# A change to a kernel

A Trainium2 kernel in Tile. Each change is traced through the code before it is run; then its result is given, and at the end why.

## The inputs

From the reference program:

~~~python
kernel_name = 'mk_conv_preact_d1_conv_nchw256_8b64b0'
def setup_inputs(seed: int = 0):
    np.random.seed(seed)
    _w = jnp.asarray
    def _rec_inputs():
        import jax
        import jax.numpy as jnp
        _gk = jax.random.key(seed)
        x = 7.22e-05 + 1 * jax.random.normal(jax.random.fold_in(_gk, 1), (32, 256, 32, 32), jnp.float32)
        return x
    x = _rec_inputs()
    def _L0_conv_setup():
        import jax, jax.numpy as jnp
        import numpy as np
        N_HEADS = 8
        EMBED_C = 256
        OUT_C = 256
        MASK_CENTER = True
        def _to_multihead(t):
            B, C, S = t.shape
            return jnp.transpose(t.reshape(B, N_HEADS, C // N_HEADS, S), (0, 1, 3, 2))
        key = jax.random.key(seed)
        ks = jax.random.split(key, 5)
        B, C, H, W = (32, 256, 32, 32)
        x = jax.random.normal(ks[0], (B, C, H, W), dtype=jnp.float32)
        s = 1.0 / np.sqrt(C)
        q_w = jax.random.normal(ks[1], (EMBED_C, C), dtype=jnp.float32) * s
        q_b = jax.random.normal(ks[2], (EMBED_C,), dtype=jnp.float32) * s
        kv_w = jax.random.normal(ks[3], (EMBED_C + OUT_C, C), dtype=jnp.float32) * s
        kv_b = jax.random.normal(ks[4], (EMBED_C + OUT_C,), dtype=jnp.float32) * s
        return {'x': x, 'q_w': q_w, 'q_b': q_b, 'kv_w': kv_w, 'kv_b': kv_b}
    _L0_conv_all = _L0_conv_setup()
    _L0_conv_in = {k: v for k, v in _L0_conv_all.items() if k in ('q_w', 'q_b', 'kv_w', 'kv_b', )}
    del _L0_conv_all
    return {
        "x": x,
        "L0_conv_q_w": _L0_conv_in["q_w"],
        "L0_conv_q_b": _L0_conv_in["q_b"],
        "L0_conv_kv_w": _L0_conv_in["kv_w"],
        "L0_conv_kv_b": _L0_conv_in["kv_b"],
    }
~~~

## The kernel

This version passes the check below. Parts that the changes do not touch are left out, as marked.

~~~python
import math
from contextlib import ExitStack
import concourse.bass as bass
import concourse.tile as tile
from concourse import mybir
from concourse.masks import make_identity
from concourse._compat import with_exitstack
F32 = mybir.dt.float32
I32 = mybir.dt.int32
AF = mybir.ActivationFunctionType
ALU = mybir.AluOpType
AX = mybir.AxisListType
ENG = mybir.EngineType
PSUM = bass.MemoryType.PSUM
P = 128
HD = 32
CPG = 8
HALF = 512
MASKED = -10000.0
LOWEST = -1.0e30
SUM_MIN = 1.0e-20
SUM_MAX = 1.0e20
HALFBANK = HALF // 2
SHORT = 3 * P
ROW = 64
KEYS = 64
@with_exitstack
def tile_norm_attention_residual(
    ctx: ExitStack,
    tc: tile.TileContext,
    x: bass.AP,
    q_w: bass.AP,
    q_b: bass.AP,
    kv_w: bass.AP,
    kv_b: bass.AP,
    out: bass.AP,
):
    nc = tc.nc
    B, C, H, W = x.shape
    S = H * W
    NG = C // P
    NB = S // P
    NH = S // HALF
    BPH = HALF // P
    SCALE = 1.0 / math.sqrt(HD)
    const = ctx.enter_context(tc.tile_pool(name="const", bufs=1))
    x_in = x.rearrange("b (g p) h w -> b p g (h w)", p=P)
    x_out = out.rearrange("b (g p) h w -> b p g (h w)", p=P)
    ident = const.tile([P, P], F32, name="ident")
    make_identity(nc, ident)
    ones = const.tile([P, 1], F32, name="ones")
    nc.gpsimd.memset(ones, 1.0)
    power = const.tile([P, NG], F32, name="power")
    nc.gpsimd.memset(power, -0.5)
    pick = const.tile([P, HD], F32, name="pick")
    nc.gpsimd.memset(pick, 1.0)
    avg = const.tile([P, P // CPG, CPG], F32, name="avg")
    nc.gpsimd.memset(avg, 1.0 / CPG)
    nc.gpsimd.affine_select(
        out=avg, in_=avg, pattern=[[-CPG, P // CPG], [0, CPG]],
        compare_op=ALU.is_ge, fill=0.0, base=0, channel_multiplier=1,
# ... lines 62 to 67 left out
    in_range = const.tile([P, ROW], F32, name="in_range")
    nc.gpsimd.memset(in_range, 1.0)
    inv_last = const.tile([P, 4, HALF // HD], F32, name="inv_last")
    place = const.tile([P, 1], mybir.dt.uint32, name="place")
    nc.gpsimd.iota(place, pattern=[[0, 1]], base=0, channel_multiplier=1)
    group_of = const.tile([P, 1], mybir.dt.uint32, name="group_of")
    nc.vector.tensor_scalar(group_of, place, 3, None, ALU.logical_shift_right)
    eps = const.tile([P, 1], F32, name="eps")
    nc.gpsimd.memset(eps, 1e-5)
    wT = const.tile([P, NG, 3 * C], F32, name="wT")
    qk_bias = const.tile([P, 2, NG], F32, name="qk_bias")
    v_bias_col = const.tile([P, NG], F32, name="v_bias_col")
    def unshifted():
        live = {}
        bank_free = [tc.alloc_semaphore(f"bank_free_{k}") for k in range(2)]
        begun = tc.alloc_semaphore("begun")
        xpool = tc.alloc_tile_pool(name="xpool", bufs=4)
        def load_part(b, g, cols):
            if (g, cols.start) == (0, 0):
                live["x", b] = xpool.tile([P, NG, S], F32, tag="x", name=f"x_{b}")
            nc.sync.dma_start(out=live["x", b][:, g, cols], in_=x_in[b, :, g, cols])
        def load(b):
            width = S if b else HALF
            for g in range(NG):
                for at in range(0, S, width):
                    load_part(b, g, slice(at, at + width))
        load(0)
        work = tc.alloc_tile_pool(name="work", bufs=2)
        qkpool = tc.alloc_tile_pool(name="qkpool", bufs=2)
        epool = tc.alloc_tile_pool(name="epool", bufs=3)
        small = tc.alloc_tile_pool(name="small", bufs=2)
        dram = tc.alloc_tile_pool(name="dram", bufs=2, space=bass.MemoryType.DRAM)
        ps_s = tc.alloc_tile_pool(name="ps_s", bufs=2, space=PSUM)
        ps_t = tc.alloc_tile_pool(name="ps_t", bufs=1, space=PSUM)
        ps_o = tc.alloc_tile_pool(name="ps_o", bufs=1, space=PSUM)
        pools = [xpool, work, qkpool, epool, small, dram, ps_s, ps_t, ps_o]
        def lone(name):
            return ps_o.tile([P, HALF], F32, tag="acc", name=name)
        def room(name):
            at = live.pop("room", None)
            if at is None:
                at = ps_s.tile([P, 2, HALF], F32, tag="sT", name=name)
                live["room"] = at
                return at[:, 0, :]
            return at[:, 1, :]
        def load_weights(junk):
            arrived = live["arrived"] = tc.alloc_semaphore("arrived")
            nc.scalar.activation(junk, live["x", 0][:, 0, HALF : HALF + 1], AF.Identity)
            nc.scalar.sem_inc(arrived, 1)
            nc.sync.wait_ge(arrived, 1)
            for n, w in enumerate((q_w, kv_w[0:C], kv_w[C : 2 * C])):
                live["wn", n] = epool.tile([P, 4, SHORT], F32, tag=f"eh{n}", bufs=1, name=f"wn_{n}")[:, :NG, :C]
                nc.sync.dma_start(out=live["wn", n], in_=w.rearrange("(o p) c -> p o c", p=P))
            nc.sync.dma_start(out=qk_bias[:, 0, :], in_=q_b.rearrange("(g p) -> p g", p=P))
            nc.sync.dma_start(out=qk_bias[:, 1, :], in_=kv_b[0:C].rearrange("(g p) -> p g", p=P))
            nc.sync.dma_start(out=v_bias_col, in_=kv_b[C : 2 * C].rearrange("(g p) -> p g", p=P))
        def turn_weights(n):
            wn = live["wn", n]
            pt = ps_s.tile([P, 2, HALF], F32, tag="sT", name=f"wt_{n}")
            for cc in range(NG):
                for o in range(NG):
                    nc.tensor.transpose(pt[:, cc, o * P : (o + 1) * P], wn[:, o, cc * P : (cc + 1) * P], ident)
            nc.scalar.copy(wT[:, :, n * C : (n + 1) * C], pt[:, :, :C])
        def keep_busy(n, width=P):
            pt = ps_s.tile([P, 2, HALF], F32, tag="sT", name="busy")
            for _ in range(n):
                nc.tensor.matmul(pt[:width, 0, :width], lhsT=ident[:, :width], rhs=ident[:, :width], start=True, stop=True)
        def product(out, lhsT, rhs, start=True, stop=True, more=1):
            for c in range(P // HD):
                part, n = slice(HD * c, HD * (c + 1)), more if c == 0 else 1
                width = rhs.shape[-1] // n
                for k in range(n):
                    cols = slice(k * width, (k + 1) * width)
                    nc.tensor.matmul(
                        out[part, cols], lhsT=lhsT[:, part], rhs=rhs[:, cols], start=start, stop=stop, skip_group_check=True
                    )
        def blocks(tokens, s, turned=False):
            of = tokens.rearrange("p (n t) -> p n t", t=P)[:, s::2, :]
            return of[:, :, ::-1] if turned else of
        def norm_channels(b, g):
            if g == 0:
                live["mv", b] = small.tile([P, NG, 2], F32, tag="mv", name=f"mv_{b}")
                live["st", b] = small.tile([P, NG, NH * 6], F32, tag="st", bufs=1, name=f"st_{b}")
            st = live["st", b][:, g, :].rearrange("p (c s) -> p c s", c=NH)
            for c in range(NH):
                nc.vector.bn_stats(st[:, c, :], live["x", b][:, g, c * HALF : (c + 1) * HALF])
            if b == 0:
                nc.vector.bn_aggr(live["mv", b][:, g, :], st)
        def norm_gather(b):
            n = NH * 6
            each = live["each", b] = dram.tile([P, NG * n], F32, tag="st", name=f"each_{b}")
            nc.sync.dma_start(out=each, in_=live.pop(("st", b)).rearrange("p g s -> p (g s)"))
        def norm_spread(b):
            n = NH * 6
            eight = small.tile([P, HALF], F32, tag="turned", bufs=1, name=f"eight_{b}")[:, : CPG * NG * n]
            live["eight", b] = eight.rearrange("p (c g s) -> p c g s", c=CPG, g=NG)
            nc.gpsimd.indirect_dma_start(
                eight, None, live["each", b].rearrange("(m c) s -> m (c s)", c=CPG),
                bass.IndirectOffsetOnAxis(ap=group_of[:, 0:1], axis=0),
            )
        def norm_groups(b):
            for g in range(NG):
                nc.vector.bn_aggr(live["mv", b][:, g, :], live["eight", b][:, :, g, :])
            mv = live["mv", b]
            live["minus_mean", b] = small.tile([P, NG], F32, tag="mean", name=f"mean_{b}")
            nc.vector.tensor_scalar(live["minus_mean", b], mv[:, :, 0], -1.0, None, ALU.mult)
            live["rstd", b] = small.tile([P, NG], F32, tag="rstd", name=f"rstd_{b}")
            nc.vector.tensor_scalar(live["rstd", b], mv[:, :, 1], 1e-5, None, ALU.add)
        def norm_mean(b):
            mv = live["mv", b]
            pm = lone(f"pm_{b}")
            product(pm[:, :NG], avg, mv[:, :, 0])
            live["dev", b] = small.tile([P, NG], F32, tag="dev", bufs=1, name=f"dev_{b}")
            nc.vector.tensor_sub(live["dev", b], mv[:, :, 0], pm[:, :NG])
            mean = small.tile([P, NG], F32, tag="mean", name=f"mean_{b}")
            nc.scalar.activation(mean, pm[:, :NG], AF.Identity, scale=-1.0)
            live["minus_mean", b] = mean
        def norm_deviation(b):
            mv, dev = live["mv", b], live["dev", b]
            nc.vector.tensor_mul(dev, dev, dev)
            nc.vector.tensor_add(dev, dev, mv[:, :, 1])
        def norm_variance(b):
            pv = lone(f"pv_{b}")
            product(pv[:, :NG], avg, live.pop(("dev", b)))
            rstd = small.tile([P, NG], F32, tag="rstd", name=f"rstd_{b}")
            live["rstd", b] = rstd
            nc.vector.tensor_scalar_add(rstd, pv[:, :NG], 1e-5)
        def norm_rstd(b):
            rstd = live["rstd", b]
            nc.gpsimd.tensor_tensor(rstd, rstd, power, ALU.pow)
            if b == 0:
                return
            live["shift", b] = small.tile([P, NG], F32, tag="shift", name=f"shift_{b}")
            nc.gpsimd.tensor_tensor(live["shift", b], live["minus_mean", b], rstd, ALU.mult)
        def norm_apply(b, hf, g, which=(0, 1)):
            if (g, which[0]) == (0, 0):
                live["xn", b, hf] = work.tile([P, NG, HALF], F32, tag="xn", bufs=2, name=f"xn_{b}_{hf}")
            xn, xt = live["xn", b, hf][:, g, :], live["x", b][:, g, hf * HALF : (hf + 1) * HALF]
            rstd = live["rstd", b][:, g : g + 1]
            for s in which:
                to, of = blocks(xn, s), blocks(xt, s, s == 1)
                if (b, hf, s) == (0, 0, 1):
                    nc.scalar.activation(to, live["less_mean"][:, g], AF.Identity, scale=rstd)
                elif b == 0:
                    nc.vector.tensor_scalar(to, of, live["minus_mean", b][:, g : g + 1], rstd, ALU.add, ALU.mult)
                else:
                    nc.scalar.activation(to, of, AF.Identity, bias=live["shift", b][:, g : g + 1], scale=rstd)
        def project_qk(b, g, n, hf, bank=room):
            key = ("qk"[n], b, g)
            if hf == 0:
                live[key] = qkpool.tile([P, S], F32, tag="qk"[n], name=f"{'qk'[n]}_{b}_{g}")
            cols = slice(hf * HALF, (hf + 1) * HALF)
            pp = bank(f"pp_{b}_{g}_{n}_{hf}")
            for cc in range(NG):
                product(
                    pp, wT[:, cc, n * C + g * P : n * C + (g + 1) * P], live["xn", b, hf][:, cc, :],
                    start=cc == 0, stop=cc == NG - 1, more=2 if (g, n, cc) == (0, 0, NG - 1) else 1,
                )
            nc.scalar.activation(
                live[key][:, cols], pp, AF.Identity, bias=qk_bias[:, n, g : g + 1], scale=(SCALE, 1.0)[n],
            )
        def project_v(b, n, bank=room):
            if n == 0:
                live["v", b] = work.tile([P, NB, C], F32, tag="v", name=f"v_{b}")
            pp = bank(f"ppv_{b}_{n}").rearrange("p (s c) -> p s c", c=C)
            hf, at = divmod(2 * n * P, HALF)
            for s in range(2):
                tokens = slice(at + s * P, at + (s + 1) * P)
                for cc in range(NG):
                    product(
                        pp[:, s, :], live["xn", b, hf][:, cc, tokens], wT[:, cc, 2 * C : 3 * C], start=cc == 0, stop=cc == NG - 1,
                    )
            nc.scalar.copy(live["v", b][:, 2 * n : 2 * n + 2, :], pp)
        def projections(b):
            def qk(n, g, hf, *bank):
                return lambda: project_qk(b, g, n, hf, *bank)
            def v(n, *bank):
                return lambda: project_v(b, n, *bank)
            early = [lone] if b == 0 else []
            return [
                qk(0, 0, 0, *early), qk(1, 0, 0), qk(0, 0, 1, *early), v(0), qk(1, 0, 1), qk(0, 1, 0, lone),
                qk(1, 1, 0), v(1), v(2), v(3), qk(0, 1, 1), qk(1, 1, 1, lone),
            ]
        def both(label, kb, first, width, at=0):
            return [(label, c, at, kb, first, width) for c in (0, KEYS)]
        def row(kb, blocks, more=()):
            return [
                ("o", 0, 0, kb + 1, (kb + 1) * P, KEYS), ("o", KEYS, 0, kb + 1, (kb + 1) * P, P),
                ("e", 0, KEYS, kb, kb * P, blocks * P),
                ("e", KEYS, P, kb, kb * P + KEYS, blocks * P - KEYS),
            ] + list(more)
        def pieces(i):
            kb, first, short, _, _ = VISITS[i]
            ops = {}
            for j in range(4):
                for label, c, at, k, q, width in short:
                    at += j * SHORT
                    while width:
# ... lines 266 to 268 left out
                        at, q, width = at + n, q + n, width - n
                for label, a, b in (("L", 0, HALF), ("La", 0, HALFBANK), ("Lb", HALFBANK, HALF)):
                    ops[j, label, None] = [(j, c, None, a, kb, first + a, b - a) for c in (0, KEYS)]
            return ops
        def program(i):
            named = pieces(i)
            order, waits = [], 0
            for word in VISITS[i][4].split():
                if word == "W":
                    order.append(waits)
                    waits += 1
                else:
                    j, label = int(word[0]), word[1:]
                    key = (j, label, None) if label[0] == "L" else (j, label[:-1], int(label[-1]))
                    order += named[key]
            raised = {}
            for n, op in enumerate(order):
                if isinstance(op, int) or op[2] is None:
                    continue
                later = [
                    m for m in range(n + 1, len(order))
                    if not isinstance(order[m], int) and order[m][2] == op[2] and order[m][0] != op[0]
                ]
# ... lines 292 to 300 left out
        def score(b, g, to, op):
            j, c, _, at, kb, first, width = op
            rows = slice(HD * j, HD * (j + 1))
            return nc.tensor.matmul(
                to[c : c + KEYS, at : at + width], lhsT=live["k", b, g][rows, kb * P + c : kb * P + c + KEYS],
                rhs=live["q", b, g][rows, first : first + width], start=True, stop=True, skip_group_check=True,
            )
        def select(to, of, odd):
            nc.gpsimd.affine_select(
                out=to, in_=of, pattern=[[0, 4], [(1, -1)[odd], P]], compare_op=ALU.is_gt, fill=0.0, base=0,
                channel_multiplier=(-1, 1)[odd],
            )
        def mask(b, g, i):
            e, eh = live["e", b, g, "L", i], live["e", b, g, "H", i]
            if i == 0:
                select(e[:, :, :P], e[:, :, :P], 0)
                nc.gpsimd.memset(e[0:1, :, 0:1], 1.0)
                select(eh[:, :, :P], eh[:, :, :P], 1)
            elif i < 4:
                square = epool.tile([P, 4, 2 * P], F32, tag="d", bufs=3, name=f"diagonal_{b}_{g}_{i}")
                live["e", b, g, "D", i] = square
                for s in range(2):
                    select(square[:, :, s * P : (s + 1) * P], eh[:, :, (1 - s) * KEYS : (3 - s) * KEYS], s)
        def scores(b, v):
            g, i = divmod(v, len(VISITS))
            name = f"{b}_{g}_{i}"
            _, _, short, sooner, _ = VISITS[i]
            order, ends, begin = PROGRAMS[i]
            wide = max(at + width for _, _, at, _, _, width in short)
            e = epool.tile([P, 4, HALF], F32, tag="e0" if i < 2 else "e", bufs=4 if i < 2 else 3, name=f"e_{name}")
            eh = epool.tile([P, 4, SHORT], F32, tag=f"eh{(b * N + v) % 3}", bufs=1, name=f"eh_{name}")
            heads = [sooner, [j for j in range(4) if j not in sooner]]
            banks = [ps_s.tile([P, 2, HALF], F32, tag="sT", name=f"sT_{name}_{a}") for a in range(2)]
            tri = ps_t.tile([P, 3 * HALF], F32, tag="tri", name=f"tri_{name}")
            long_of = {j: banks[a][:, n, :] for a in range(2) for n, j in enumerate(heads[a])}
            first, rest = [], []
            for n, op in enumerate(order):
                if isinstance(op, int):
                    live["free", op] = live.get(("free", op), 0) + list(ends.values()).count(op)
                    wait = nc.tensor.wait_ge(bank_free[op], live["free", op])
                    for ins in first:
                        tc.declare_no_dep(wait.ins, ins.ins, reason="the semaphore orders them")
                    continue
                ins = score(b, g, long_of[op[0]] if op[2] is None else tri, op)
                if n in ends:
                    ins.then_inc(bank_free[ends[n]], 1)
                if op[2] is not None:
                    if n < begin:
                        tc.no_tile_sem_insts.add(ins.ins.name)
                        first.append(ins)
                    else:
                        rest.append(ins)
            for lo in rest:
                for ins in first:
                    tc.declare_no_dep(lo.ins, ins.ins, reason="the semaphore orders them")
            for a in range(2):
                step = heads[a][1] - heads[a][0]
                nc.scalar.activation(e[:, heads[a][0] : heads[a][1] + 1 : step, :], banks[a], AF.Exp)
            if v == N - 3:
                nc.scalar.sem_inc(begun, 1)
            exp = nc.scalar.activation(
                eh[:, :, :wide], tri.rearrange("p (j q) -> p j q", q=SHORT)[:, :, :wide], AF.Exp
            )
            for ins in first:
                tc.add_to_no_dep_group(f"first_{name}", ins.ins)
                tc.add_to_no_dep_group("first", ins.ins)
            tc.declare_no_dep(exp.ins, group=f"first_{name}", reason="through the last products")
            tc.declare_fence(exp.ins, group=f"first_{name}")
            live["e", b, g, "L", i], live["e", b, g, "H", i] = e, eh
            mask(b, g, i)
        def tile_of(b, g, at):
            kind, i, cols = at
            return live["e", b, g, kind, i][:, :, cols]
        def values(b, v, part):
            g, i = divmod(v, len(VISITS))
            hf, *parts = PRODUCTS[i]
            total = sum(map(len, parts))
            for n, (at, kb, of) in enumerate(parts[part], part * len(parts[0])):
                first, last = FIRST[hf] == i and n == 0, LAST[hf] == i and n == total - 1
                if first:
                    live["acc"] = lone(f"acc_{b}_{g}_{hf}")
                acc, e = live["acc"], tile_of(b, g, at)
                for j in range(4):
                    h = 4 * g + j
                    nc.tensor.matmul(
                        acc[HD * j : HD * (j + 1), of], lhsT=live["v", b][:, kb, h * HD : (h + 1) * HD],
                        rhs=e[:, j, :], start=first, stop=last, skip_group_check=True,
                    )
            if part and LAST[hf] == i:
                if (b, g, hf) == (B - 1, NG - 1, NH - 1):
                    live["num", b, NH * g + hf] = acc
                else:
                    num = work.tile([P, HALF], F32, tag="num", bufs=8, name=f"num_{b}_{g}_{hf}")
                    nc.scalar.copy(num, acc)
                    live["num", b, NH * g + hf] = num
        def add_keys(b, v):
            g, i = divmod(v, len(VISITS))
            for to, at in ADDS[i]:
                to = tile_of(b, g, to)
                nc.vector.tensor_add(to, to, tile_of(b, g, at))
            hf = PRODUCTS[i][0]
            if LAST[hf] == i:
                live["sum", b, g, hf] = live["e", b, g, "L", hf]
        def fold(b, n, rows):
            total = live["sum", b, *divmod(n, NH)]
            if (n, rows) == (1, HD):
                nc.gpsimd.drain()
            if (n, rows) == (1, 2 * HD):
                nc.gpsimd.wait_ge(begun, b + 1)
            nc.gpsimd.dma_start(out=total[:rows], in_=total[rows : 2 * rows], accum_op=ALU.add)
        def stack(b, n):
            if n == 0:
                live["folded", b] = work.tile([P, 4, HALF], F32, tag="folded", bufs=1, name=f"folded_{b}")
            total = live.pop(("sum", b, *divmod(n, NH)))
            nc.sync.dma_start(out=live["folded", b][n * HD : (n + 1) * HD], in_=total[:HD])
        def sum_folded(b, heads):
            if heads.start == 0:
                live["rows", b] = small.tile([P, ROW], F32, tag="rows", name=f"rows_{b}")
            for j in heads:
                turned = small.tile([P, HALF], F32, tag="turned", bufs=1, name=f"turned_{b}_{j}")
                nc.vector.transpose(turned, live["folded", b][:, j, :])
                nc.vector.tensor_reduce(
                    live["rows", b][:, j * HALF // HD : (j + 1) * HALF // HD],
                    turned.rearrange("p (k r) -> p k r", r=HD), AX.X, ALU.add,
                )
        def sum_keys(pd, e, of, start=True, stop=True):
            for j in range(4):
                nc.tensor.matmul(
                    pd[HD * j : HD * (j + 1), of], lhsT=pick, rhs=e[:, j, :],
                    start=start, stop=stop, skip_group_check=True,
                )
        def sums(n, parts, more=True):
            start = ("pd", n) not in live
            if start:
                live["pd", n] = room(f"pd_{n}")
            for k, (at, of) in enumerate(parts):
                sum_keys(
                    live["pd", n], tile_of(B - 1, n // NH, at), of, start and k == 0, k == len(parts) - 1 and not more
                )
            if n == 3:
                live["den", n] = live["pd", n]
            elif not more:
                live["den", n] = small.tile([P, HALF], F32, tag="den", bufs=2, name=f"den_{n}")
                nc.scalar.copy(live["den", n], live["pd", n])
        def check(rows, least, most):
            nc.vector.scalar_tensor_tensor(in_range, rows, least, in_range, ALU.is_ge, ALU.mult)
            nc.vector.scalar_tensor_tensor(in_range, rows, most, in_range, ALU.is_le, ALU.mult)
        def invert(b):
            rows = live["rows", b]
            check(rows, SUM_MIN, SUM_MAX)
            inv = small.tile([P, ROW], F32, tag="inv", name=f"inv_{b}")
            nc.vector.reciprocal(inv, rows)
            turned = small.tile([P, ROW], F32, tag="inv_turned", name=f"inv_turned_{b}")
            nc.vector.transpose(turned, inv)
            spread = live["spread", b] = dram.tile([2, 4, 2, HALF], F32, tag="inv", name=f"inverses_{b}")
            nc.sync.dma_start(
                out=spread.rearrange("a n j (m c) -> (n j m) a c", c=HD), in_=turned.rearrange("p (a c) -> p a c", a=2),
            )
        def with_scores(ahead=0):
            v = live["visit"]
            more = [n for i in range(v + 1, v + 1 + ahead) for n in PROGRAMS[i % len(VISITS)][1].values()]
            nc.sync.wait_ge(bank_free[0], live["free", 0] + more.count(0))
        def spread_inverses(b, h):
            if h == 0:
                live["rb", b] = work.tile([P, 4, HALF], F32, tag="rb", bufs=1, name=f"rb_{b}")
            nc.sync.dma_start(
                out=live["rb", b][h * HD : (h + 1) * HD],
                in_=live["spread", b][h // 2, :, h % 2, :].unsqueeze(0).broadcast_to([HD, 4, HALF]),
            )
        def invert_here(b, n, within=slice(0, HALF)):
            if ("rb", b) not in live:
                live["rb", b] = work.tile([P, 4, HALF], F32, tag="folded", bufs=1, name="rb_last")
            k = (within.stop - within.start) // HD
            turned = small.tile([P, HALF], F32, tag="turned", bufs=1, name=f"turned_{b}_{n}_{within.start}")[:, : k * HD]
            nc.vector.transpose(turned, live["den", n][:, within])
            inv = inv_last[:, n, within.start // HD : within.stop // HD]
            nc.vector.reciprocal(inv, turned.rearrange("p (k r) -> p k r", r=HD)[:, :, 0])
            nc.vector.transpose(
                live["rb", b][:, n, within].rearrange("p (k r) -> p k r", r=HD),
                inv.unsqueeze(2).broadcast_to([P, k, HD]),
            )
        def finish(b, n, within=slice(0, HALF), later=None, queue=nc.sync):
            g, hf = divmod(n, NH)
            cols = slice(hf * HALF + within.start, hf * HALF + within.stop)
            num, rb, xt = live["num", b, n], live["rb", b][:, n, within], live["x", b]
            num = num[:, within]
            nc.vector.tensor_mul(num, num, rb)
            start, count = within.start // P, (within.stop - within.start) // P
            for s in range(min(count, 2)):
                nc.vector.scalar_tensor_tensor(
                    blocks(rb, s), blocks(num, s, (start + s) % 2 == 1), v_bias_col[:, g : g + 1],
                    blocks(xt[:, g, cols], s), ALU.add, ALU.add,
                )
            if cols.start == 0:
                nc.vector.tensor_copy(rb[:, 0:1], xt[:, g, 0:1])
            send = lambda: queue.dma_start(out=x_out[b, :, g, cols], in_=rb)
            if later is None:
                send()
            else:
                later(send)
        def end_last(b):
            both = [slice(0, HALF - P), slice(HALF - P, HALF)]
            for part in both:
                invert_here(b, 3, part)
            last = inv_last.rearrange("p n k -> p (n k)")
            bounds = [small.tile([P, ROW], F32, tag=tag, name=f"{tag}_last") for tag in ("rows", "inv")]
            nc.gpsimd.tensor_scalar(bounds[0], last, 1.0 / SUM_MAX, None, ALU.is_ge)
# ... lines 508 to 511 left out
            count = const.tile([1, 1], F32, name="count")
            nc.scalar.activation(pc[0:1, :ROW], pc[0:1, :ROW], AF.Identity, accum_out=count)
            inside = const.tile([1, 1], I32, name="inside")
            nc.scalar.copy(inside, count)
            for part in both:
                finish(b, 3, part, queue=nc.sync if part.start == 0 else nc.scalar)
            return inside
        Q = lambda a, b: slice(int(a * P), int(b * P))
        WHOLE = "1s0 2s1 3s2 0L 2L 1L 3L W 0s0 1s1 W 2s2"
        VISITS = [
# ... lines 522 to 533 left out
        N = NG * len(VISITS)
        PROGRAMS = [program(i) for i in range(len(VISITS))]
        PRODUCTS = [
# ... lines 537 to 554 left out
        FIRST, LAST = (0, 2), (1, 4)
        ADDS = [
# ... lines 557 to 562 left out
            [
                (("L", 1, Q(3, 4)), ("H", 3, Q(1.5, 2.5))), (("L", 1, Q(3.5, 4)), ("H", 3, Q(2.5, 3))),
                (("L", 1, Q(0, 4)), ("L", 3, Q(0, 4))), (("L", 1, Q(0, 2)), ("D", 2, Q(0, 2))),
            ],
            [
                (("L", 1, Q(1, 4)), ("H", 4, Q(0, 3))), (("L", 1, Q(0, 4)), ("L", 4, Q(0, 4))),
                (("L", 1, Q(2, 4)), ("D", 3, Q(0, 2))),
            ],
        ]
        WHOLE_OF = [(("L", n % NH, Q(0, 4)), Q(0, 4)) for n in range(NG * NH)]
        FIRST_ROWS = [(("H", 0, Q(0, 3)), Q(1, 4)), (("D", 1, Q(0, 2)), Q(2, 4)), (("H", 1, Q(1.5, 2.5)), Q(3, 4))]
        SECOND = [(("L", 2, Q(0, 4)), Q(0, 4)), (("H", 2, Q(1.5, 3)), Q(2, 3.5))]
        THIRD = [
            (("L", 3, Q(0, 4)), Q(0, 4)), (("D", 2, Q(0, 2)), Q(0, 2)),
            (("H", 3, Q(1.5, 2.5)), Q(3, 4)), (("H", 3, Q(2.5, 3)), Q(3.5, 4)),
        ]
        FOURTH = [(("D", 3, Q(0, 2)), Q(2, 4)), (("L", 4, Q(0, 4)), Q(0, 4)), (("H", 4, Q(0, 3)), Q(1, 4))]
        at, after = {}, {}
        def when(i, f, where=at):
            where.setdefault(i, []).append(f)
        def prepare(b, whens):
            for n, f in zip(whens, [
                lambda: norm_channels(b, 0), lambda: norm_channels(b, 1), lambda: norm_gather(b), lambda: norm_spread(b),
                lambda: norm_groups(b), lambda: norm_rstd(b),
            ] + [lambda hf=hf, g=g: norm_apply(b, hf, g) for hf, g in ((0, 0), (0, 1), (1, 0))]
              + [lambda s=s: norm_apply(b, 1, 1, (s,)) for s in range(2)]):
                if n is None:
                    f()
                elif isinstance(n, tuple):
                    n[1].setdefault(n[0], []).insert(0, f)
                else:
                    when(n, f, after)
        PROJECT = (-5, -4, -2, -3, 0, 1, 1, -1, 2, 4, 3, 6)
        PREPARE = (-12, -11, -10, -10, -9, -8, -7, -6, -4, -4, -3)
        SUMS = (4, 6, 8, 11)
        STACK = (6, 9, 11, 14)
        LOAD = 5
        SPREAD = (1, 1, 3, 4)
        FINISH = (N + 11, N + 11, N + 12, N + 13)
        every = range(4)
        ALIGN = 52, 0, 16
        with tc.manual_schedule(engines={ENG.PE, ENG.Activation, ENG.DVE, ENG.Pool, ENG.SP}):
            junk = small.tile([P, 1], F32, tag="most", name="junk")
            nc.scalar.activation(junk, ones, AF.Exp)
            load_weights(junk)
            for _ in range(ALIGN[0]):
                nc.vector.drain()
            for _ in range(ALIGN[1]):
                nc.gpsimd.wait_ge(live["arrived"], 1)
            keep_busy(56, HD)
            for g in range(NG):
                norm_channels(0, g)
            norm_mean(0)
            keep_busy(6, HD)
            odd = work.tile([P, 4, HALF], F32, tag="folded", bufs=1, name="less_mean")[:, 0, :]
            live["less_mean"] = odd.rearrange("p (g n t) -> p g n t", g=NG, t=P)
            for g in range(NG):
                nc.scalar.activation(
                    live["less_mean"][:, g], blocks(live["x", 0][:, g, :HALF], 1, True), AF.Identity,
                    bias=live["minus_mean", 0][:, g : g + 1],
                )
            if B > 1:
                nc.scalar.sem_inc(live["arrived"], 1)
                nc.sync.wait_ge(live["arrived"], 2)
                load(1)
            for _ in range(ALIGN[2]):
                nc.sync.drain()
            norm_deviation(0)
            norm_variance(0)
            turn_weights(0)
            norm_rstd(0)
            for hf in range(NH):
                for g in range(NG):
                    norm_apply(0, hf, g)
                if hf == 0:
                    turn_weights(1)
                    keep_busy(1)
                    turn_weights(2)
                    nc.vector.tensor_scalar_mul(qk_bias[:, 0, :], qk_bias[:, 0, :], SCALE)
            units = projections(0)
            for n, f in zip((None, None, 0, None, 0, 1, 1, 1) + PROJECT[8:], units):
                if n is None:
                    f()
                else:
                    when(n, f)
            if B > 1:
                prepare(1, (None, None, None, None, 1, 2, 3, 4, 6, 6, 7))
            for b in range(B):
                first, last = b * N, b == B - 1
                if b >= 1:
                    for n, f in zip(PROJECT, projections(b)):
                        when(first + n, f)
                if b >= 2:
                    for n in range(NG * NH):
                        cols = slice(n % NH * HALF, (n % NH + 1) * HALF)
                        v = max(first - 2 * N + LOAD, 0)
                        if n % NH == 0:
                            when(v, lambda n=n: with_scores(n // NH))
                        when(v, lambda b=b, n=n, cols=cols: load_part(b, n // NH, cols))
                    prepare(b, [
                        (first + n, after) if k == 1 else first + n for k, n in enumerate(PREPARE)
                    ])
                if not last:
                    for n in every:
                        v = first + SUMS[n]
                        when(v, lambda b=b, n=n: fold(b, n, 2 * HD), at if n == 0 else after)
                        when(v + 1, lambda b=b, n=n: fold(b, n, HD), after)
                        when(first + STACK[n], lambda b=b, n=n: stack(b, n), at if n else after)
                    late = b == B - 2
                    v = first + N + (4 if late else 5)
                    when(v, lambda b=b: sum_folded(b, every[:2]), after)
                    when(v + 1, lambda b=b: sum_folded(b, every[2:]), after)
                    when(v + 2, lambda b=b: invert(b))
                    for n in every:
                        at_visit = v + 2 + (0 if late else SPREAD[n])
                        if not late and n > 1:
                            when(at_visit, with_scores)
                        when(at_visit, lambda b=b, n=n: spread_inverses(b, n))
                    for n in every:
                        v = first + (N + 8 + n // 2 if late else FINISH[n])
                        later = None if late else lambda send, first=first, v=v, n=n: when(*((first + 2 * N + 3, send) if n < 2 else (v + 1, send, after)))
                        when(v, lambda b=b, n=n, later=later: finish(b, n, later=later), after)
                else:
                    when(first + 4, lambda: sums(0, WHOLE_OF[:1], False), after)
                    when(first + 5, lambda: sums(1, WHOLE_OF[1:2] + THIRD + FOURTH, False), after)
                    when(first + 7, lambda: sums(2, WHOLE_OF[2:3] + FIRST_ROWS, False), after)
                    for n, v in enumerate((6, 7, 8)):
                        when(first + v, lambda b=b, n=n: invert_here(b, n), after)
                        when(first + v, lambda b=b, n=n: finish(b, n), after)
            for i in range(B * N + 1):
                live["visit"] = i
                live.pop("room", None)
                if i < B * N:
                    scores(*divmod(i, N))
                b, v = divmod(i - 1, N)
                if i == B * N:
                    sums(3, FOURTH, False)
                if i:
                    values(b, v, 0)
                for f in at.pop(i, ()):
                    f()
                if i:
                    values(b, v, 1)
                    if b < B - 1 or v < 3:
                        add_keys(b, v)
                if i == B * N - 1:
                    sums(3, WHOLE_OF[3:] + SECOND + THIRD)
                for f in after.pop(i, ()):
                    f()
            assert not at and not after
            inside = end_last(B - 1)
        for p in reversed(pools):
            p.release()
        for ins in nc.cur_bb.bb.instructions:
            if "TilePoolBoundary op=release" in ins.concise():
                tc.declare_no_dep(ins, group="first", reason="exponentials behind them are waited for")
        return inside
    def shifted():
        with ExitStack() as inner:
            pool = inner.enter_context(tc.tile_pool(name="g_pool", bufs=1))
            ps = inner.enter_context(tc.tile_pool(name="g_ps", bufs=1, space=PSUM))
            v_bias = pool.tile([P, C], F32, name="v_bias")
            nc.sync.dma_start(out=v_bias, in_=kv_b[C : 2 * C].rearrange("(o c) -> o c", o=1).broadcast_to([P, C]))
            masked_bias = pool.tile([P, 1], F32, name="masked_bias")
            nc.gpsimd.memset(masked_bias, MASKED)
            hidden_i = pool.tile([P, NB], I32, name="hidden_i")
            nc.gpsimd.iota(hidden_i, pattern=[[-P, NB]], base=S, channel_multiplier=-1)
            hidden = pool.tile([P, NB], F32, name="hidden")
            nc.gpsimd.tensor_copy(hidden, hidden_i)
            mask = pool.tile([P, 2 * S], F32, name="mask")
# ... lines 733 to 737 left out
            head_rows = pool.tile([P, 4], F32, name="head_rows")
# ... lines 739 to 747 left out
            head_cols = pool.tile([P, 4 * P], F32, name="head_cols")
# ... lines 749 to 751 left out
            with tc.For_i(0, B, 1) as b:
                xt = pool.tile([P, NG, S], F32, name="g_x")
                nc.sync.dma_start(out=xt, in_=x_in[bass.ds(b, 1)].rearrange("o p g s -> p (o g) s"))
                mv = pool.tile([P, NG, 2], F32, name="g_mv")
                for g in range(NG):
                    st = pool.tile([P, NH, 6], F32, name="g_st")
                    for c in range(NH):
                        nc.vector.bn_stats(st[:, c, :], xt[:, g, c * HALF : (c + 1) * HALF])
                    nc.vector.bn_aggr(mv[:, g, :], st)
                pp = ps.tile([P, HALF], F32, name="g_pp")
                nc.tensor.matmul(pp[:, :NG], lhsT=avg, rhs=mv[:, :, 0], start=True, stop=True)
                mean = pool.tile([P, NG], F32, name="g_mean")
                nc.scalar.activation(mean, pp[:, :NG], AF.Identity, scale=-1.0)
                dev = pool.tile([P, NG], F32, name="g_dev")
                nc.gpsimd.tensor_tensor(dev, mv[:, :, 0], mean, ALU.add)
                nc.gpsimd.tensor_tensor(dev, dev, dev, ALU.mult)
                nc.gpsimd.tensor_tensor(dev, dev, mv[:, :, 1], ALU.add)
                nc.tensor.matmul(pp[:, :NG], lhsT=avg, rhs=dev, start=True, stop=True)
                rstd = pool.tile([P, NG], F32, name="g_rstd")
                nc.scalar.activation(rstd, pp[:, :NG], AF.Identity, bias=eps)
                nc.gpsimd.tensor_tensor(rstd, rstd, power, ALU.pow)
                xn = pool.tile([P, NG, S], F32, name="g_xn")
                for g in range(NG):
                    nc.vector.tensor_scalar(
                        xn[:, g, :], xt[:, g, :], mean[:, g : g + 1], rstd[:, g : g + 1], ALU.add, ALU.mult
                    )
                v = pool.tile([P, NB * C], F32, name="g_v")
                still = pool.tile([P, NG, P], F32, name="g_still")
# ... lines 780 to 786 left out
                y = pool.tile([P, NG * S], F32, name="g_y")
                nc.gpsimd.tensor_copy(y, xt.rearrange("p g s -> p (g s)"))
                with tc.For_i(0, NG, 1) as g:
                    qk = pool.tile([P, 2 * S], F32, name="g_qk")
                    for n in range(2):
                        nc.gpsimd.tensor_copy(still, wT[:, :, bass.ds(n * C + g * P, P)])
                        for hf in range(NH):
                            for cc in range(NG):
                                nc.tensor.matmul(
# ... lines 796 to 802 left out
                    vg = pool.tile([P, NB, P], F32, name="g_vg")
                    nc.gpsimd.tensor_copy(vg, v.rearrange("p (k c) -> p k c", c=C)[:, :, bass.ds(g * P, P)])
                    with tc.For_i(0, NB, 1) as i, tc.For_i(0, 4, 1) as j:
                        qj = pool.tile([P, P], F32, name="g_qj")
                        nc.scalar.activation(qj, qk[:, bass.ds(i * P, P)], AF.Identity, scale=head_rows[:, bass.ds(j, 1)])
                        sc = ps.tile([P, S], F32, name="g_sc")
                        for hf in range(NH):
                            nc.tensor.matmul(
                                sc[:, hf * HALF : (hf + 1) * HALF], lhsT=qj,
                                rhs=qk[:, S + hf * HALF : S + (hf + 1) * HALF], start=True, stop=True,
                            )
                        e = pool.tile([P, S], F32, name="g_e")
                        nc.vector.tensor_add(e, sc, mask[:, bass.ds(S - i * P, S)])
                        shift = pool.tile([P, 1], F32, name="g_shift")
                        nc.vector.tensor_reduce(shift, e, AX.X, ALU.max)
                        nc.vector.tensor_scalar(shift, shift, -1.0, -MASKED, ALU.mult, ALU.min)
                        rest = pool.tile([P, 1], F32, name="g_rest")
                        nc.scalar.activation(rest, shift, AF.Exp, bias=masked_bias)
                        nc.gpsimd.tensor_tensor(rest, rest, hidden[:, bass.ds(i, 1)], ALU.mult)
                        total = pool.tile([P, 1], F32, name="g_total")
                        nc.scalar.activation(e, e, AF.Exp, bias=shift, accum_out=total)
                        nc.gpsimd.tensor_tensor(total, total, rest, ALU.add)
                        nc.vector.reciprocal(total, total)
                        nc.scalar.activation(e, e, AF.Identity, scale=total)
                        vj = pool.tile([P, NB, P], F32, name="g_vj")
                        nc.gpsimd.tensor_tensor(
                            vj, vg, head_cols[:, bass.ds(j * P, P)].unsqueeze(1).broadcast_to([P, NB, P]), ALU.mult
                        )
                        pt = ps.tile([P, S], F32, name="g_pt")
                        for k in range(NB):
                            nc.tensor.transpose(pt[:, k * P : (k + 1) * P], e[:, k * P : (k + 1) * P], ident)
                        eT = pool.tile([P, S], F32, name="g_eT")
                        nc.scalar.copy(eT, pt)
                        acc = ps.tile([P, P], F32, name="g_acc")
# ... lines 837 to 841 left out
                        nc.vector.tensor_add(y[:, cols], y[:, cols], acc)
                nc.sync.dma_start(
                    out=x_out[bass.ds(b, 1)].rearrange("o p g s -> p (o g) s"), in_=y.rearrange("p (g s) -> p g s", g=NG)
                )
    inside = unshifted()
    ALL = 3 * P * ROW
# ... lines 848 to 852 left out
_INS = ["x", "L0_conv_q_w", "L0_conv_q_b", "L0_conv_kv_w", "L0_conv_kv_b"]
def kernel(**inputs):
# ... lines 855 to 861 left out
    for name in _INS:
        a = _np.ascontiguousarray(inputs[name])
        arrays[f"in_{name}_dram"] = a
        args.append(nc.dram_tensor(f"in_{name}_dram", a.shape, _mybir.dt.from_np(a.dtype), kind="ExternalInput").ap())
    shape = inputs["x"].shape
    args.append(nc.dram_tensor("out_0_dram", shape, _mybir.dt.float32, kind="ExternalOutput").ap())
# ... lines 868 to 872 left out
~~~

## The check

Each version is built for the chip and then run in the instruction-level simulator with its race detector on. The run must end, and the outputs must be finite and agree with the reference within bounds. A version can fail by a data race, a semaphore race, a deadlock, NaN or inf, wrong values, a read of memory that it has not written, or a refusal by the build. The simulator fills memory that was never written with NaN and refuses most reads of bytes that still belong to an earlier tile. Tile gives a tile its slot at its first write; tiles of one tag take their slots in the order in which the code first writes them, while other ready work may be reordered; a deadlock over slots is found when the kernel is built.

## Change 1, to the kernel above

~~~diff
--- before.py
+++ after.py
@@ -23,6 +23,7 @@
 HALFBANK = HALF // 2
 SHORT = 3 * P
 ROW = 64
+TURN = 16
 KEYS = 64
 @with_exitstack
 def tile_norm_attention_residual(
@@ -410,19 +411,22 @@
             nc.gpsimd.dma_start(out=total[:rows], in_=total[rows : 2 * rows], accum_op=ALU.add)
         def stack(b, n):
             if n == 0:
-                live["folded", b] = work.tile([P, 4, HALF], F32, tag="folded", bufs=1, name=f"folded_{b}")
+                live["folded", b] = work.tile([P, 4, HALFBANK], F32, tag="stacked", bufs=1, name=f"folded_{b}")
             total = live.pop(("sum", b, *divmod(n, NH)))
-            nc.sync.dma_start(out=live["folded", b][n * HD : (n + 1) * HD], in_=total[:HD])
+            for s in range(2):
+                at = n * HD + s * TURN
+                nc.sync.dma_start(
+                    out=live["folded", b][at : at + TURN], in_=total[:TURN, :, s * HALFBANK : (s + 1) * HALFBANK]
+                )
         def sum_folded(b, heads):
             if heads.start == 0:
                 live["rows", b] = small.tile([P, ROW], F32, tag="rows", name=f"rows_{b}")
-            for j in heads:
-                turned = small.tile([P, HALF], F32, tag="turned", bufs=1, name=f"turned_{b}_{j}")
-                nc.vector.transpose(turned, live["folded", b][:, j, :])
-                nc.vector.tensor_reduce(
-                    live["rows", b][:, j * HALF // HD : (j + 1) * HALF // HD],
-                    turned.rearrange("p (k r) -> p k r", r=HD), AX.X, ALU.add,
-                )
+            turned = small.tile([P, HALF], F32, tag="turned", bufs=1, name=f"turned_{b}_{heads.start}")
+            nc.vector.transpose(turned, live["folded", b][:, heads.start : heads.stop, :].rearrange("p j q -> p (j q)"))
+            nc.vector.tensor_reduce(
+                live["rows", b].rearrange("p (j s k) -> p j k s", s=2, k=HALFBANK // HD)[:, heads.start : heads.stop],
+                turned.rearrange("p (j k s r) -> p j k s r", j=len(heads), s=2, r=TURN), AX.X, ALU.add,
+            )
         def sum_keys(pd, e, of, start=True, stop=True):
             for j in range(4):
                 nc.tensor.matmul(
@@ -469,7 +473,7 @@
             )
         def invert_here(b, n, within=slice(0, HALF)):
             if ("rb", b) not in live:
-                live["rb", b] = work.tile([P, 4, HALF], F32, tag="folded", bufs=1, name="rb_last")
+                live["rb", b] = xpool.tile([P, NG, S], F32, tag="x", name="rb_last").rearrange("p g (hf q) -> p (g hf) q", hf=NH)
             k = (within.stop - within.start) // HD
             turned = small.tile([P, HALF], F32, tag="turned", bufs=1, name=f"turned_{b}_{n}_{within.start}")[:, : k * HD]
             nc.vector.transpose(turned, live["den", n][:, within])
@@ -595,7 +599,7 @@
         PROJECT = (-5, -4, -2, -3, 0, 1, 1, -1, 2, 4, 3, 6)
         PREPARE = (-12, -11, -10, -10, -9, -8, -7, -6, -4, -4, -3)
         SUMS = (4, 6, 8, 11)
-        STACK = (6, 9, 11, 14)
+        STACK = (7, 10, 12, 15)
         LOAD = 5
         SPREAD = (1, 1, 3, 4)
         FINISH = (N + 11, N + 11, N + 12, N + 13)
@@ -614,7 +618,7 @@
                 norm_channels(0, g)
             norm_mean(0)
             keep_busy(6, HD)
-            odd = work.tile([P, 4, HALF], F32, tag="folded", bufs=1, name="less_mean")[:, 0, :]
+            odd = work.tile([P, 4, HALFBANK], F32, tag="stacked", bufs=1, name="less_mean").rearrange("p j q -> p (j q)")[:, :HALF]
             live["less_mean"] = odd.rearrange("p (g n t) -> p g n t", g=NG, t=P)
             for g in range(NG):
                 nc.scalar.activation(
@@ -667,9 +671,10 @@
                         v = first + SUMS[n]
                         when(v, lambda b=b, n=n: fold(b, n, 2 * HD), at if n == 0 else after)
                         when(v + 1, lambda b=b, n=n: fold(b, n, HD), after)
-                        when(first + STACK[n], lambda b=b, n=n: stack(b, n), at if n else after)
+                        when(v + 2, lambda b=b, n=n: fold(b, n, TURN), after)
+                        when(first + STACK[n], lambda b=b, n=n: stack(b, n), after)
                     late = b == B - 2
-                    v = first + N + (4 if late else 5)
+                    v = first + N + 5
                     when(v, lambda b=b: sum_folded(b, every[:2]), after)
                     when(v + 1, lambda b=b: sum_folded(b, every[2:]), after)
                     when(v + 2, lambda b=b: invert(b))
~~~

### Trace

1. Hunks, in order.
 - Constants: `TURN = 16`.
 - `stack`: tile becomes [128, 4, 256], tag `stacked`, work pool, bufs=1; each n now sends two 16-partition DMAs on SP.
 - `sum_folded`: one transpose and one five-dimensional reduce per pair of heads; `turned` and `rows`.
 - `invert_here`: `rb_last` moves from tag `folded` to xpool tag `x` (bufs=4).
 - `STACK` goes from (6, 9, 11, 14) to (7, 10, 12, 15).
 - `less_mean`: same bytes wanted, from the `stacked` tag.
 - Scheduling: a third fold with `TURN` at v + 2; every stack in `after`; `sum_folded` of batch B-2 at N+5 instead of N+4.

2. Visit count. `ADDS` and `PRODUCTS` name visits 0 to 4, `LAST = (1, 4)`, so `len(VISITS)` is 5, N = 10, and B = 32. `add_keys(b, v)` runs in iteration v+1, so the sums exist at iterations 2, 5, 7 and 10 of a batch. Folds with 64 rows start at 4, 6, 8, 11, with 32 rows at 5, 7, 9, 12, with 16 rows at 6, 8, 10, 13. Stacks come at 7, 10, 12, 15. Does `live.pop(("sum", ...))` ever run before the last fold? Each stack is at least one iteration after its 16-row fold, so no KeyError.

3. The third fold: `total[:16] += total[16:32]`. After the first two, rows 0..31 hold partial sums, so rows 0..15 then hold the whole. It reads bytes that the 32-row fold wrote. Two DMAs on one queue are not ordered by the queue, as the Trainium skill's page on DMA says, and an accumulate needs the earlier DMA's semaphore. Both go through Tile-tracked APs of the same tile, so the wait is emitted. Pool neighbours at iteration 6: the 16-row fold of n=0 is registered before n=1's `nc.gpsimd.wait_ge(begun, b + 1)`, so it is not behind that wait. At iteration 8 the 16-row fold of n=1 precedes n=2's first.

4. Layout in `stack`. n=1, s=1 writes partitions 48..63 from `total[:16, :, 256:512]`, shape [16, 4, 256] on both sides. Last trip n=3, s=1 writes 112..127. All 128 partitions are written, by eight DMAs, so the transpose meets no unwritten bytes.

5. Index algebra in `sum_folded`. For heads 0..1 the input is 512 columns, c = j*8 + k with k in 0..7. A 32x32 block transpose gives out[32n+i, 32c+m] = in[32n+m, 32c+i], with m = 16s + r. Free index = j*256 + k*32 + s*16 + r, which is exactly `p (j k s r)` with j=2, s=2, r=16, hence k=8. The reduce leaves [p, j, k, s]. Its output view is `p (j s k) -> p j k s`, offset j*16 + s*8 + k. A query q = 256s + 32k + i belonged at j*16 + q//32 = j*16 + 8s + k formerly. They agree. For heads 2..3, `[:, 2:4]` selects the upper 32 columns. `invert` therefore reads the same layout as before.

6. Is the reduce's operand legal? Input has four free dimensions, with steps 256, 32, 16, 1, contiguous; output has three, with steps 16, 1, 8. The Trainium skill's SBUF page describes an operand as a start address plus pairs of a 4-D layout, with channels counted separately, so four free pairs fit. Both operands are in SBUF at partition 0. AX.X takes the innermost r.

7. `stacked` with one buffer. `folded_b` is first written at iteration 7 of batch b. The previous tile's readers are `sum_folded(b-1)` at first+N+5 and +6, which are iterations 5 and 6 of batch b. They are emitted earlier, so the slot can be had. For b=0 the earlier tile is `less_mean`, read by ACT in the prologue. It takes `[:, :512]` of 1024 flattened columns, NG*2*128 = 512, matching the two halves written per g.

8. Slots of `e0` (four buffers: visits 0, 1, 5, 6 of each batch). n=0 is rewritten at iteration 10 (stack 7), n=1 at 11 (stack after 10), n=2 at 15 (stack 12), n=3 at 16 (stack after 15). Every read is emitted before the next writer, the tightest with no iteration to spare.

9. Stack n=3 at iteration 15 now falls on SP behind iteration 5 of the next batch: `with_scores(0)`, loads, `with_scores(1)`, loads. Could this form a cycle? `with_scores(1)` holds SP until PE finishes the bank_free[0] increments of the scores of iteration 16. The exponentials of iteration 16 write n=3's `e0` slot and so wait for that stack. What do the matmuls of iteration 16 need? Two `sT` slots, freed by ACT's exponentials and the projection read of iteration 15, and `tri`, freed by iteration 15's exp. None needs an exponential of iteration 16. So PE reaches the count, SP goes on, the stack lands, ACT proceeds.

10. DVE in the same place. `after` at 15 holds `stack(b,3)` registered before `sum_folded(b, every[:2])`, so the read follows its write in program order. DVE stalls there; does PE up to the scores of 16 want a later DVE instruction? The norm chain for batch b+2 runs on DVE at 8, 9 and 11; `num` copied at 15 reuses a buffer that `finish(b-1, 1)` released at 11; `add_keys` at 15 comes before. No later DVE work is needed. The loads at 15 reuse the slot of x_{b-1}, whose `finish` is at 11 to 13. No cycle.

11. `rb_last` in xpool: x_0..x_31 are 32 tiles over four slots, so the 33rd takes x_28's slot. `finish(28)` reads x_28 at iterations 301 to 303; the first write of `rb_last` is at 316, in `invert_here(31, 0)`. x_29, x_30 and x_31 keep theirs. The view `p g (hf q) -> p (g hf) q` has g step 1024 and hf step 512, so n = 2g + hf has step 512: the [128, 4, 512] shape which `finish` and `invert_here` index.

12. Batch 30, one iteration later: sums at 315 and 316, `invert` then spreads at 317 (that order of registration), `finish` after 318 and 319, within the loop's last iteration of 320. Tag `rb`, one buffer: rb_29's last sends are at 313 and 314, before the spread at 317. `turned`, one buffer: `sum_folded` and `invert_here` at 316 use it one after another on DVE. The `folded` tag no longer exists, so `invert_here` at 316 has nothing to collide with; `assert not at and not after` holds.

13. Space: work loses 8 KiB and gains 4 KiB per partition; xpool does not grow. `end_last` is partly left out, but the new `rb_last` view has the shape that it used.

14. Weighing: indices agree, slots are emitted in a feasible order, and no wait circles back. The riskiest new access is the n=3 stack against the exponential of iteration 16, with SP held by `with_scores(1)`; it is closed because that wait counts only score matmuls, which precede those exponentials. A remaining doubt is the five-dimensional reduce in the builder. The forecast is a pass.

Verdict before the run: it passes the check (chance of passing: 83 in 100).

### Result

The version passed the check.

## Why change 1 passed

A near version read memory that it had not written, or went out of bounds:

~~~text
RuntimeError: Attempt to read data for sbuf tensor folded_30_27010 (id: 1602) accessed memory that's potentially conflicting with
  - folded_29_26150 (line 414, id: 1552)
~~~

From that version to this one:

~~~diff
--- before.py
+++ after.py
@@ -675,5 +675,5 @@
                         when(first + STACK[n], lambda b=b, n=n: stack(b, n), after)
                     late = b == B - 2
-                    v = first + N + (4 if late else 5)
+                    v = first + N + 5
                     when(v, lambda b=b: sum_folded(b, every[:2]), after)
                     when(v + 1, lambda b=b: sum_folded(b, every[2:]), after)
~~~

The change is most exposed in batch B-2, whose `sum_folded` used to run one iteration earlier than the others. The change moves the last entry of `STACK` from 14 to 15, so partitions 96 to 127 of `folded_30` are written in the `after` list of visit first + 15. `sum_folded` transposes all 128 partitions, so its first call must not come before that. The line `v = first + N + 5` puts it at first + 15. In the same list `stack` is appended before it, and Tile orders the read behind the two DMAs.

The near version kept `(4 if late else 5)`. For b = 30 that reads at 314, while `stack(30, 3)` comes at 315. The one slot of tag `stacked` still held batch 29's bytes in partitions 96 to 127. The message names exactly this pair: a read of `folded_30_27010` over `folded_29_26150`. The kernel before the change was safe with N + 4 because `STACK[3]` was 14, and `stack` stood ahead of `sum_folded` there too.

The deciding rule, no read of bytes that still belong to an earlier tile, is the simulator's, stated in the check and shown by the message. On a chip the near version would likely sum stale rows; not run.

The trace in hindsight. Step 10 decided it: "registered before `sum_folded(b, every[:2])`, so the read follows its write in program order". Step 12 carries this to batch 30, with sums at 315 and 316, but does not say that 314 would have preceded the last stack. Step 14 ranks another access as riskiest, the n=3 stack against the exponential of iteration 16.

Recounted: 301 to 303 for `finish` of batch 28, 316 for `rb_last`, 313 and 314 for the last sends of batch 29, and 8 KiB against 4 KiB all hold.

The pass settles, for the build and simulator, the doubt over the reduce with four free dimensions and the SP wait of step 9. Step 13 leans in part on `end_last`, which is partly left out.

To carry over. When a change delays the last of several writes that fill one tile, recompute for every batch, the special-cased ones included, the visit and list position of the first read of the whole tile.
